# A change to a kernel

A Trainium2 kernel in raw Bass. Each change is traced through the code before it is run; then its result is given, and at the end why.

## The inputs

From the reference program:

~~~python
kernel_name = 'mk_xattn_ffn_d1_seqx_r4_fa3e8d'
~~~

The reference program's inputs, by name, type and shape:

~~~text
x: float32 [8, 256, 512]
fside_S2_0: float32 [256]
ctx_2048: float32 [8, 256, 512]
L0_xattn_k: float32 [32, 512]
L0_ffn_gate_w: float32 [8, 512]
L0_ffn_shared_wg: float32 [704, 512]
L0_ffn_shared_wu: float32 [704, 512]
L0_ffn_shared_wd: float32 [512, 704]
L0_ffn_exp_wg: float32 [8, 352, 512]
L0_ffn_exp_wu: float32 [8, 352, 512]
L0_ffn_exp_wd: float32 [8, 512, 352]
~~~

## The kernel

This version passes the check below. Parts that the changes do not touch are left out, as marked.

~~~python
from contextlib import ExitStack
import concourse.bass as bass
from concourse import mybir
ALU = mybir.AluOpType
ACT = mybir.ActivationFunctionType
AX_X = mybir.AxisListType.X
F32 = mybir.dt.float32
F16 = mybir.dt.float16
I32 = mybir.dt.int32
U32 = mybir.dt.uint32
P = 128
B, S, L = 8, 256, 512
NH = 8
H = S // NH
LB = L // P
HG = 8
G = H // HG
RG = HG * NH
TG = B * RG
Q = TG // P
T = B * S
COLS = B * NH * NH
E = 8
FF = 352
FK = -(-FF // P)
SFF = 704
SM = -(-SFF // P)
HALF = SFF % P
SH_GU = LB * 2 * SFF
SH_W = SH_GU + SM * L
SH_PIECE = 1024
SH_PIECES = -(-SH_W // SH_PIECE)
EX_W = 2 * LB * FF + FK * L
EX_PARTS = 4
EX_PIECE = EX_W // EX_PARTS
TILES = 2 * T // P + E - 1
# ... lines 37 to 42 stand in the diff
WS = 256.0
SLOTS = -(-TILES // RING) * RING
CONST_W = 4 * P + 20 + SLOTS + Q + 1
KREV = L + P
SPLITS = 3
DVE_LOWS = (0, 1, 3, 5, 7, 9, 11) + tuple(range(2 * HG - 2, H, 2))
DOWN_AT = SM
def xattn_moe(nc, x, ctx, ctx_hidden, skip, krev, gate_w, shared_w, expert_w, consts, table0, zeros, out):
    split_filters = nc.dram_tensor("split_filters", [H, 2 * KREV], F16).ap()
    filters = bass.AP(split_filters.tensor, 0, [[2 * KREV, H], [1, P], [KREV, 2], [1, L]])
    first_filter = bass.AP(krev.tensor, krev.offset, [[1, P], [1, L]])
# ... lines 54 to 61 stand in the diff
        def sem(name):
            return stack.enter_context(nc.semaphore(name))
        ps = stack.enter_context(nc.psum_tensor("banks", [P, 8, 512], F32))
        arena = sb("arena", [P, E * EX_W], F32)
        place = [0]
        def carve(words):
            place[0] += words
            return arena[:, place[0] - words:place[0]]
        kv = [carve(LB * COLS) for _ in range(2)]
        kvh = [carve(LB * COLS // 2).bitcast(F16) for _ in range(SPLITS)]
        kvl = [carve(LB * COLS // 2).bitcast(F16) for _ in range(SPLITS)]
# ... lines 73 to 75 left out
        filt_raw = carve(L).bitcast(F16)
        filt = [carve(L).bitcast(F16) for _ in range(2)]
        ctx_tok = carve(Q * L).rearrange("p (q l) -> p q l", q=Q)
        x_tok2 = carve(Q * L).rearrange("p (q l) -> p q l", q=Q)
        filt_all = prod[0:H, 0:KREV]
        filt_split = prod[0:H, KREV:2 * KREV].bitcast(F16)
        place[0] = E * EX_W - SH_W
        shared_gu = carve(SH_GU)
        shared_d = carve(SH_W - SH_GU)
        gu_h, gu_l = shared_gu[:, 0:SH_GU // 2].bitcast(F16), shared_gu[:, SH_GU // 2:SH_GU].bitcast(F16)
        d_n = SH_W - SH_GU
# ... lines 87 to 93 stand in the diff
        silu = sb("silu", [P, 512], F32)
        hm = sb("hm", [P, 512], F32)
        skipped = [hm, silu]
        hTh = sb("hTh", [P, SM, TG], F16)
        hTl = sb("hTl", [P, SM, TG], F16)
        stages = sb("stages", [P, 2 * EX_PIECE], F32)
        stage = [stages[:, 0:EX_PIECE], stages[:, EX_PIECE:2 * EX_PIECE],
                 x_tok[1].rearrange("p q l -> p (q l)")[:, 0:EX_PIECE], mixT[:, 0:EX_PIECE]]
        early = {1: 3 * EX_W, 2: 4 * EX_W, 4: 5 * EX_W}
        order = [0, 2, 1] + list(range(3, E))
        def raw_piece(e, c):
            if e in early:
                return arena[:, early[e] + c * EX_PIECE:early[e] + (c + 1) * EX_PIECE]
            return stage[c]
        def high_done(e, c):
# ... lines 109 to 117 stand in the diff
        minus_half = con[:, 4 * P + 8:4 * P + 12]
        first_row = con[:, 4 * P + 12:4 * P + 20]
# ... lines 120 to 122 left out
        tok_ids = sb("tok_ids", [P, Q], I32)
        skip_col = sb("skip_col", [P, G], F32)
        gate_raw = sb("gate_raw", [P, LB * E], F32)
        gate_h = sb("gate_h", [P, LB * E], F16)
        gate_l = sb("gate_l", [P, LB * E], F16)
# ... lines 128 to 137 left out
        picked = sb("picked", [P, Q + 1, E], F16)
        masks16 = sb("masks16", [P, 2 * P], F16)
        before16, ones16 = masks16[:, 0:P], masks16[:, P:2 * P]
        rank = sb("rank", [P, Q, E], F32)
# ... lines 142 to 148 stand in the diff
        next_row = sb("next_row", [P, E], F32)
        n_i = sb("n_i", [1, E], I32)
        n_f = sb("n_f", [1, E], F32)
        n_end = sb("n_end", [1, E], F32)
        pad_row = sb("pad_row", [P, E], I32)
        past, past_n = (mixT[0:1, EX_PIECE + i * SLOTS * E:EX_PIECE + (i + 1) * SLOTS * E]
                        .rearrange("p (t e) -> p t e", e=E) for i in range(2))
        t_start = mixT[0:1, EX_PIECE + 2 * SLOTS * E:EX_PIECE + 2 * SLOTS * E + SLOTS]
        t_exp = sb("t_exp", [1, SLOTS], F32)
        t_row = sb("t_row", [1, SLOTS], F32)
        tile_row = sb("tile_row", [1, SLOTS], I32)
        tile_w = sb("tile_w", [1, SLOTS], I32)
        tile_need = sb("tile_need", [1, SLOTS], I32)
        tile_prev = sb("tile_prev", [1, SLOTS], I32)
        turned_rows = xf.rearrange("p t a c -> p (t a c)").bitcast(F32)
        x2 = x_tok2.rearrange("p q l -> p (q l)")
        hidden = [t.rearrange("p m c -> p (m c)").bitcast(F32)[:, TG:TG + SH_PIECE] for t in (hTh, hTl)]
        shared_stage = [turned_rows[:, 0:SH_PIECE], turned_rows[:, SH_PIECE:2 * SH_PIECE],
                        x2[:, 0:SH_PIECE], x2[:, SH_PIECE:2 * SH_PIECE], stage[0][:, 0:SH_PIECE],
                        stage[1][:, 0:SH_PIECE], x2[:, 0:SH_PIECE], hidden[0], hidden[1]]
        ids = [sb(f"ids{i}", [P, 2], I32) for i in range(RING)]
        xg = [normed[:, i, :].bitcast(F16).rearrange("p (a t) -> p a t", t=P) for i in range(RING)]
        yg = [turned_rows[:, i * L:(i + 1) * L] for i in range(RING)]
        by_token, by_hidden = ([t[:, EX_PIECE + i * FK * P:EX_PIECE + (i + 1) * FK * P].bitcast(F16) for i in range(2)]
                               for t in (x_tok[1].rearrange("p q l -> p (q l)"), mixT))
        whole = (FK - 1) * P
        hm_tail = slice(FK * P - FF + whole, FK * P)
# ... lines 176 to 195 left out
        early_in = {e: [sem(f"early_in{e}{c}") for c in range(EX_PARTS)] for e in early}
        init_done = sem("init_done")
# ... lines 198 to 204 stand in the diff
        added = [sem(f"added{i}") for i in range(2)]
        kv_ready = sem("kv_ready")
# ... lines 207 to 225 left out
        xf_high = sem("xf_high")
        xf_low = sem("xf_low")
        xf_in = sem("xf_in")
# ... lines 229 to 233 left out
        pair_ready = sem("pair_ready")
# ... lines 235 to 288 left out
        def turn_bank(name, g, k):
            n = sum(len(list(turns_of(*w))) for w in turn_order[:turn_order.index((name, g))])
            return bank[6 + (n + k) % 2]
# ... lines 292 to 317 left out
        def shared_piece(i, down, gate_up):
            if i >= DOWN_AT:
                return down[:, (i - DOWN_AT) * SH_PIECE:(i - DOWN_AT + 1) * SH_PIECE]
# ... lines 321 to 328 left out
        pieces_after = [[divmod(i, EX_PARTS) for i in range(3 * EX_PARTS + sum(split_after[:m]),
                                                            3 * EX_PARTS + sum(split_after[:m + 1]))]
                        for m in range(SM)]
# ... lines 332 to 334 left out
        def _(sp):
# ... lines 336 to 342 left out
            def load_context(g):
                sp.wait_ge(skip_done, Q * g)
                load_rows(ctx_tok, ctx_rows[g], ctx_in[g])
# ... lines 346 to 351 left out
            def load_shared(i):
                if i == DOWN_AT:
                    sp.dma_start(shared_raw(i)[:, L:SH_PIECE], shared_w[:, L:SH_PIECE]).then_inc(shared_in[i], 16)
                    for copy in range(2):
                        sp.dma_start(shared_raw(i)[copy * HALF:(copy + 1) * HALF, 0:L], shared_w[0:HALF, 0:L]
                                     ).then_inc(shared_in[i], 16)
                    return
                if i >= DOWN_AT:
                    sp.dma_start(shared_raw(i), shared_w[:, (i - DOWN_AT) * SH_PIECE:(i - DOWN_AT + 1) * SH_PIECE]
                                 ).then_inc(shared_in[i], 16)
                    return
                for half in range(shared_loads(i)):
                    at = shared_w.offset + d_n + half * (SFF - HALF) + i * P
                    sp.dma_start(as_piece(shared_raw(i), i)[:, :, half, :],
                                 bass.AP(shared_w.tensor, at, [shared_w.ap[0], [2 * SFF, LB], [1, P]])
                                 ).then_inc(shared_in[i], 16)
            def load_piece(e, c):
                done = early_in[e][c] if e in early else stage_in[c]
                sp.dma_start(raw_piece(e, c), expert_w[bass.ds(e, 1), :, c * EX_PIECE:(c + 1) * EX_PIECE]
# ... lines 371 to 376 left out
            def turn_rows(g):
                if g > 0:
                    sp.wait_ge(gu_ready, SM * g)
# ... lines 380 to 386 stand in the diff
                    sp.dma_start(x_tok[0][b2 * RG:(b2 + 1) * RG, 2 * half:2 * half + 2, :],
                                 x_rows[0].rearrange("(q t) r l -> t r q l", t=2)[b2][:, 2 * half:2 * half + 2, :]
# ... lines 389 to 395 left out
            sp.dma_start(gate_raw[:], gate_w).then_inc(small_in, 16)
            load_rows(ctx_tok, ctx_rows[0], ctx_in[0])
# ... lines 398 to 405 stand in the diff
            load_shared(1)
            load_shared(2)
# ... lines 408 to 423 left out
            for g in range(1, G):
# ... lines 425 to 442 left out
                elif g == 2:
                    sp.wait_ge(base_stored, 32)
                    load_rows(x_tok[0], x_rows[3], x_in[3])
                for h in range(5, HG + 2):
                    if s0 + h < H:
# ... lines 448 to 454 stand in the diff
            load_piece(0, 2)
            sp.wait_ge(mix_done, H)
# ... lines 457 to 465 left out
            sp.wait_ge(rows_sent, 16 * 2 * Q * (G - 1))
            load_expert(4)
# ... lines 468 to 491 stand in the diff
            def turn_hidden(t, slot):
                if not isinstance(t, int) or t >= 2:
# ... lines 494 to 499 left out
                sp.dma_start(by_hidden[slot].rearrange("p (a t) -> p a t", t=P), by_token[slot], transpose=True
                             ).then_inc(hidden_in[slot], 16)
# ... lines 502 to 527 left out
            sp.wait_ge(init_done, 48)
# ... lines 529 to 531 left out
        def _(pool):
            def outer(s, tiles=None):
# ... lines 534 to 539 left out
                for lb in range(LB):
                    a = slice(lb * B, (lb + 1) * B)
                    nc.gpsimd.tensor_tensor(
                        kv[s % 2][:, lb * COLS:(lb + 1) * COLS].rearrange("p (b j i) -> p b j i", i=NH, j=NH),
                        v[:, a, None, :].to_broadcast(shape), c[:, a, :, None].to_broadcast(shape),
                        ALU.mult).then_inc(kv_ready, 1)
            def first_inverse_root(half):
                q = slice(2 * half, 2 * half + 2)
                pool.wait_ge(first_var, half + 1)
                nc.gpsimd.tensor_tensor(rstd[:, q], var_eps[:, q], minus_half[:, q], ALU.pow).then_inc(first_rstd, 1)
            def low_parts(s):
                if s not in DVE_LOWS:
                    pool.wait_ge(kvh_ready, s + Q)
                    for lb in range(LB):
                        c = slice(lb * COLS, (lb + 1) * COLS)
# ... lines 555 to 558 left out
                nc.gpsimd.tensor_tensor(rstd[:], var_eps[:], minus_half, ALU.pow).then_inc(rstd_ready, 1)
            def place(q, k):
                return bass.IndirectOffsetOnAxis(ap=row[:, q, k:k + 1], axis=0)
# ... lines 562 to 576 stand in the diff
                                        shared_piece(i, d_h, gu_h), ALU.subtract).then_inc(shared_l, 1)
            def expert_low(e, c):
                pool.wait_ge(piece_h, high_done(e, c))
                at, raw = e * (2 * EX_W) + c * EX_PIECE, raw_piece(e, c)
                for i in range(2):
                    w = slice(i * EX_PIECE // 2, (i + 1) * EX_PIECE // 2)
                    last = nc.gpsimd.tensor_tensor(experts[:, at + EX_W:at + EX_W + EX_PIECE][:, w], raw[:, w],
                                                   experts[:, at:at + EX_PIECE][:, w], ALU.subtract)
                last.then_inc(piece_l_pool, 1)
            pool.wait_ge(const_in, 16)
            first_inverse_root(0)
            first_inverse_root(1)
            pool.wait_ge(cT_in[0], 16)
            pool.wait_ge(tokT_done, Q)
# ... lines 591 to 593 left out
            for g in range(G):
                s0 = g * HG
                for h in range(HG):
# ... lines 597 to 599 left out
                        pool.wait_ge(cT_in[g + 1], 16)
                    if s0 + h + 2 < H:
# ... lines 602 to 609 stand in the diff
                        inverse_root(2 * g + 1)
                    for i in pieces_at.get((g, h), ()):
                        piece(i)
                if g == 0:
# ... lines 614 to 625 stand in the diff
                    pool.wait_ge(added[1 - slot % 2], other)
                pool.sem_inc(pool_passed, 1)
                if own is not None:
                    pool.wait_ge(added[slot % 2], own)
                pool.sem_inc(pool_passed, 1)
                pool.wait_ge(base_stored, 32 * G)
                nc.gpsimd.indirect_dma_start(
                    out=out, out_offset=bass.IndirectOffsetOnAxis(ap=ids[slot][:, 0:1], axis=0),
                    in_=yg[slot], in_offset=None, compute_op=ALU.add).then_inc(added[slot % 2], 16)
            def before_of(t):
                return pool.value_load(tile_prev[0:1, bass.ds(t, 1)], min_val=16, max_val=16 * TILES)
# ... lines 637 to 648 left out
        def _(pe):
# ... lines 650 to 680 left out
            def prepare(g, tiles=range(Q)):
                for q in tiles:
                    t = take()
                    pe.wait_ge(v_ready, Q * g + q + 1)
                    transpose_tile(t, lambda lb: normed[:, q, lb * P:(lb + 1) * P], tokT_ready)
# ... lines 686 to 693 left out
            def logits(g):
                turn[0] += Q
                t = take()
                pe.wait_ge(xf_in, 16 * Q * (g + 1))
# ... lines 698 to 713 left out
            def gate_up(g, m, banks=(GATE, UP), ahead=0):
                pe.wait_ge(hm_done, SM * g + m + 1 - ahead)
# ... lines 716 to 736 left out
            def down(g, q, first=0, end=SM):
                if q >= 2 and g < G - 1 and first == 0:
                    pe.wait_ge(base_ready, Q * g + q - 1)
                if q == 0:
                    pe.wait_ge(hm_done, SM * (g + 1) + (1 if g < G - 1 else 0))
                    pe.wait_ge(hl_ready, SM * (g + 1) - 1)
                    down_products(g, q, end=SM - 1)
                    pe.wait_ge(hl_ready, SM * (g + 1))
# ... lines 745 to 835 left out
            def tile_gate_up(t, slot, n, w):
                pe.wait_ge(rows_in[slot], 16 * n)
# ... lines 838 to 852 left out
            def tile_down(t, slot, n, w):
                if n is None:
                    pe.wait_ge(r_hl, t + 1)
                else:
                    pe.wait_ge(hidden_in[slot], 16 * n)
# ... lines 858 to 895 left out
        def _(act):
# ... lines 897 to 907 left out
            def first_filter_high():
                act.wait_ge(first_filt_in, 16)
                nc.scalar.activation(filt[0][:, 0:L].rearrange("p (t l) -> p t l", t=1),
                                     backward(filt_raw.bitcast(F32), 1), ACT.Copy, scale=WS).then_inc(first_filt_high, 1)
# ... lines 912 to 925 left out
            def layer_norm(src, done, tiles=range(Q)):
                for q in tiles:
                    nc.scalar.activation(normed[:, q, :], src[:, q, :], ACT.Identity, bias=shift[:, q:q + 1],
# ... lines 929 to 933 left out
            def turned(g, tiles=range(Q)):
                if g >= 2:
                    act.wait_ge(mix_done, HG * (g - 1))
                for q in tiles:
                    act.wait_ge(tokT_ready, Q * g + q + 1)
                    nc.scalar.copy(vT[g % 2].rearrange("p (a t) -> p a t", a=LB)[:, :, q * P:(q + 1) * P],
                                   turn_bank("prep", g, q).rearrange("p (a t) -> p a t", a=LB)
                                   ).then_inc(tokT_done, 1)
            def feed_norm(g):
# ... lines 943 to 956 stand in the diff
                                     ACT.Sigmoid, scale=1 / WS).then_inc(score_ready, 1)
            def gated(g, m, gate=GATE):
                act.wait_ge(gu_ready, SM * g + m + 1)
                p = slice(0, HALF if half_tile(m) else P)
                nc.scalar.activation(silu[p, :], gate[p, :], ACT.Silu, scale=1 / WS).then_inc(silu_ready, 1)
                act.wait_ge(hm_done, SM * g + m + 2)
                if g > 0:
                    act.wait_ge(down_ready, Q * g)
                elif m == 2:
                    act.wait_ge(shared_l, SH_PIECES)
                nc.scalar.copy(hTh[p, bass.ds(m, 1), :].rearrange("p o t -> p (o t)"), hm[p, :]).then_inc(hh_ready, 1)
            def expert(e, *parts):
                for c in parts or range(EX_PARTS):
                    high = experts[:, e * (2 * EX_W) + c * EX_PIECE:e * (2 * EX_W) + (c + 1) * EX_PIECE]
                    if e == 3 and c == 0:
                        act.wait_ge(piece_l_pool, EX_PARTS)
                    elif e == 4 and c == 0:
                        act.wait_ge(piece_l, low_count(2))
                    elif e == 5 and c == 0:
# ... lines 976 to 980 left out
                    nc.scalar.activation(high, raw_piece(e, c), ACT.Copy, scale=WS).then_inc(piece_h, 1)
            def expert_for_pool(e, c):
                act.wait_ge(early_in[e][c], 16)
                raw = raw_piece(e, c)
                at = e * (2 * EX_W) + c * EX_PIECE
                nc.scalar.activation(experts[:, at:at + EX_PIECE], raw, ACT.Copy, scale=WS)
                nc.scalar.activation(raw, raw, ACT.Copy, scale=WS).then_inc(piece_h, 1)
            def shared(i):
                act.wait_ge(shared_in[i], 16 * shared_loads(i))
                raw = shared_raw(i)
                nc.scalar.activation(shared_piece(i, d_h, gu_h), as_piece(raw, i), ACT.Copy, scale=WS)
                nc.scalar.activation(raw, raw, ACT.Copy, scale=WS).then_inc(piece_h, 1)
            act.wait_ge(filt_all_in, 16)
            nc.scalar.activation(filt_split[:, 0:KREV], filt_all, ACT.Copy, scale=WS).then_inc(filt_split_h, 1)
            nc.scalar.activation(filt_all, filt_all, ACT.Copy, scale=WS).then_inc(filt_split_h, 1)
# ... lines 996 to 1005 left out
            nc.scalar.activation(gate_h[:], gate_raw[:], ACT.Copy, scale=WS).then_inc(gate_split_h, 1)
# ... lines 1007 to 1067 left out
            def tile_silu(t):
                act.wait_ge(r_gate, t + 1)
                nc.scalar.activation(silu[:, 0:FF], bank[0][:, 0:FF], ACT.Silu, scale=1 / WS).then_inc(r_silu, 1)
            def tile_out(t, slot, n):
                act.wait_ge(ids_in[slot], 16 * n)
                act.wait_ge(r_down, t + 1)
                if n > 1 if isinstance(n, int) else True:
                    act.wait_ge(added[slot % 2], 16 * ((RING // 2) * (n - 2) + slot // 2 + 1))
                nc.scalar.activation(yg[slot], bank[4], ACT.Copy, scale=ids[slot][:, 1:2].bitcast(F32)
                                     ).then_inc(r_y, 1)
            def tile_high(t, slot, n):
                act.wait_ge(r_hm, t + 1)
                if not isinstance(n, int) or n > 0:
                    act.wait_ge(hidden_in[slot], 16 * n)
                nc.scalar.copy(by_token[slot][:, 0:FK * P], hm[:, 0:FK * P]).then_inc(r_hh, 1)
            def tile_turned_high(t, slot):
                act.wait_ge(r_hT, t - (TILES - TURNED_LAST) + 1)
                nc.scalar.copy(by_hidden[slot][:, 0:FK * P], bank[3][:, 0:FK * P]).then_inc(r_hh, 1)
# ... lines 1086 to 1108 left out
        def _(dve):
            steps = [0]
            def link(*ins):
                for i in ins:
                    i.then_inc(dve_step, 1)
                    steps[0] += 1
                dve.wait_ge(dve_step, steps[0])
# ... lines 1116 to 1125 left out
            def first_shift_by(half):
                q = slice(2 * half, 2 * half + 2)
                dve.wait_ge(first_rstd, half + 1)
                nc.vector.scalar_tensor_tensor(out=shift[:, q], in0=meanvar[:, q, 0], scalar=-1.0, in1=rstd[:, q],
                                               op0=ALU.mult, op1=ALU.mult).then_inc(first_shift, 1)
# ... lines 1131 to 1137 left out
            def first_outer(q):
# ... lines 1139 to 1145 left out
                for b in range(pairs_of):
                    a = slice(pairs_of * q + b, None, B)
                    last = nc.vector.tensor_tensor(to[:, :, b], v[:, :, b, None, :].to_broadcast(shape),
                                                   c[:, a, :, None].to_broadcast(shape), ALU.mult)
# ... lines 1150 to 1162 left out
            def products(s, h, g, blocks=range(LB)):
                if s > 0:
                    dve.wait_ge(mix_done, s)
                for n in blocks:
                    dve.wait_ge(conv_ready, LB * s + n + 1)
                    c = heads(cT[g % 2])[:, n * B:(n + 1) * B, h * NH:(h + 1) * NH]
                    nc.vector.tensor_tensor(
                        prod[:, n * COLS:(n + 1) * COLS].rearrange("p (b j i) -> p b j i", i=NH, j=NH),
                        bank[n].rearrange("p (b j i) -> p b j i", i=NH, j=NH),
                        c[:, :, None, :].to_broadcast([P, B, NH, NH]), ALU.mult).then_inc(prod_done, 1)
# ... lines 1173 to 1177 left out
            def tile_moments(src, tiles):
                link(*[nc.vector.bn_stats(stats[:, q, :], src[:, q, :]) for q in tiles])
            def moments(src, tiles=range(Q)):
                tile_moments(src, tiles)
                link(*[nc.vector.bn_aggr(meanvar[:, q, :], stats[:, q, :]) for q in range(Q)])
                nc.vector.tensor_scalar(var_eps[:], meanvar[:, :, 1], EPS, None, ALU.add).then_inc(var_ready, 1)
            def shift_by(done):
                nc.vector.scalar_tensor_tensor(out=shift[:], in0=meanvar[:, :, 0], scalar=-1.0, in1=rstd[:],
                                               op0=ALU.mult, op1=ALU.mult).then_inc(done, 1)
# ... lines 1187 to 1192 left out
            def skip_product(g, q):
                if q >= 2:
                    dve.wait_ge(skipsum_ready, Q * g + q - 1)
                if g > 0:
                    dve.wait_ge(hl_ready, SM * (g - 2) + 4 + q // 2 if g > 1 else 1 + q // 2)
                dve.wait_ge(v_ready, Q * g + q + 1)
                dve.wait_ge(ctx_in[g], 32)
                nc.vector.scalar_tensor_tensor(out=skipped[q % 2][:], in0=ctx_tok[:, q, :], scalar=skip_col[:, g:g + 1],
                                               in1=normed[:, q, :], op0=ALU.mult, op1=ALU.mult).then_inc(skip_ready, 1)
            def skip_term(g, q):
                dve.wait_ge(skipsum_ready, Q * g + q + 1)
                t, r = turn_bank("skip", g, q), x_tok[g % 3][:, q, :]
                link(nc.vector.tensor_tensor(t, t, ctx_tok[:, q, :], ALU.mult))
                nc.vector.tensor_tensor(r, t, r, ALU.add).then_inc(skip_done, 1)
            def feed_low(g, tiles=range(Q)):
# ... lines 1208 to 1214 stand in the diff
                link(*[nc.vector.max(top[:, q, :], score[:, q, :]) for q in range(Q)])
                link(*[nc.vector.max_index(topi[:, q, :], top[:, q, :], score[:, q, :]) for q in range(Q)])
                link(nc.vector.tensor_copy(topf[:], topi[:, :, 0:2]))
                shape = [P, Q, 2, E]
                for k in range(2):
# ... lines 1220 to 1222 left out
                    link(i)
                nc.vector.tensor_tensor(picked[:, 0:Q, :], onehot[:, :, 0, :], onehot[:, :, 1, :], ALU.add
                                        ).then_inc(picked_ready, 1)
# ... lines 1226 to 1232 stand in the diff
                                             next_row[:, None, :].to_broadcast([P, Q, E]), ALU.add))
                nc.vector.tensor_tensor(next_row[:], next_row[:], t[:, Q * E:(Q + 1) * E], ALU.add
                                        ).then_inc(rank_used, 1)
                for k in range(2):
                    i = nc.vector.tensor_tensor(rankhot[:, :, k, :], onehot[:, :, k, :], rank[:], ALU.mult)
                    link(i)
                link(nc.vector.tensor_reduce(rowf[:], rankhot[:], AX_X, ALU.add))
                link(nc.vector.tensor_copy(row[:], rowf[:]),
                     nc.vector.tensor_scalar(pad_row[:], next_row[:], part_no, None, ALU.add),
                     nc.vector.tensor_scalar(tok_ids[:], row_base, float(RG * g), None, ALU.add),
                     nc.vector.tensor_tensor(wsum[:], top[:, :, 0], top[:, :, 1], ALU.add))
# ... lines 1244 to 1252 stand in the diff
                link(nc.vector.tensor_scalar(n_i[:], n_f[:], float(P - 1), None, ALU.add))
                link(nc.vector.tensor_scalar(n_i[:], n_i[:], P.bit_length() - 1, None, ALU.arith_shift_right))
                link(nc.vector.tensor_copy(n_f[:], n_i[:]))
                link(nc.vector.tensor_tensor_scan(n_end[:], ones[0:1, 0:E], n_f[:], 0.0, ALU.mult, ALU.add))
                shape = [1, SLOTS, E]
                link(nc.vector.tensor_tensor(past[:], tile_no[:, :, None].to_broadcast(shape),
                                             n_end[:, None, :].to_broadcast(shape), ALU.is_ge))
                link(nc.vector.tensor_tensor(past_n[:], past[:], n_f[:, None, :].to_broadcast(shape), ALU.mult),
                     nc.vector.tensor_reduce(t_exp[:], past[:], AX_X, ALU.add))
                link(nc.vector.tensor_reduce(t_start, past_n[:], AX_X, ALU.add),
                     nc.vector.scalar_tensor_tensor(out=t_row[:], in0=t_exp[:], scalar=float(EROWS // P), in1=tile_no,
                                                    op0=ALU.mult, op1=ALU.add))
                link(nc.vector.tensor_tensor(t_row[:], t_row[:], t_start, ALU.subtract),
                     nc.vector.tensor_scalar(tile_w[:], t_exp[:], float(E - 1), float(2 * EX_W), ALU.min, ALU.mult))
                link(nc.vector.tensor_scalar(t_start, t_exp[:], float(E - 1), None, ALU.min),
                     nc.vector.tensor_scalar(tile_prev[:], tile_no, 1.0, None, ALU.add))
                follows = slice(1, SLOTS)
                link(nc.vector.tensor_scalar(tile_need[:], t_start, 1.0, float(EX_PARTS), ALU.max, ALU.mult),
                     nc.vector.tensor_tensor(t_exp[:, follows], t_exp[:, follows], t_start[:, 0:SLOTS - 1], ALU.is_equal),
                     nc.vector.tensor_scalar(tile_prev[:], tile_prev[:], 1, None, ALU.arith_shift_right))
                link(nc.vector.tensor_copy(t_start, tile_prev[:]))
                link(nc.vector.tensor_tensor(t_start[:, follows], t_start[:, follows], t_exp[:, follows], ALU.subtract))
                link(nc.vector.tensor_scalar(tile_prev[:], t_start, 16.0, None, ALU.mult))
                nc.vector.tensor_scalar(tile_row[:], t_row[:], float(E * EROWS // P), float(P), ALU.min, ALU.mult
                                        ).then_inc(tiles_ready, 1)
            def gated(g, m, up=UP):
                dve.wait_ge(silu_ready, SM * g + m + 1)
                if not isinstance(m, int) or SM * g + m > 0:
                    dve.wait_ge(hl_ready, SM * g + m)
                p = slice(0, HALF if half_tile(m) else P)
                if half_tile(m):
                    up = GATE[HALF:2 * HALF, :]
                nc.vector.scalar_tensor_tensor(out=hm[p, :], in0=up, scalar=1 / WS, in1=silu[p, :], op0=ALU.mult,
                                               op1=ALU.mult).then_inc(hm_done, 1)
                dve.wait_ge(hh_ready, SM * g + m + 1)
                one = "p o t -> p (o t)"
                low = hTh[HALF:2 * HALF, 0:1, :] if half_tile(m) else hTl[p, bass.ds(m, 1), :]
                nc.vector.tensor_tensor(low.rearrange(one), hm[p, :], hTh[p, bass.ds(m, 1), :].rearrange(one), ALU.subtract
                                        ).then_inc(hl_ready, 1)
            def add_shared(g, q):
                dve.wait_ge(down_ready, Q * g + q + 1)
                r = x_tok[g % 3][:, q, :]
                nc.vector.scalar_tensor_tensor(out=r, in0=down_bank(g, q), scalar=1 / WS, in1=r, op0=ALU.mult,
                                               op1=ALU.add).then_inc(base_ready, 1)
            def mixed(g):
                for q in range(Q):
# ... lines 1299 to 1305 left out
                    nc.vector.scalar_tensor_tensor(out=r, in0=turn_bank("out", g, q), scalar=1 / WS, in1=r,
                                                   op0=ALU.mult, op1=ALU.add).then_inc(x1_done, 1)
# ... lines 1308 to 1312 left out
            def expert_piece(e, c):
                at = e * (2 * EX_W) + c * EX_PIECE
                dve.wait_ge(piece_h, high_done(e, c))
                nc.vector.scalar_tensor_tensor(
                    out=experts[:, bass.ds(at + EX_W, EX_PIECE)], in0=raw_piece(e, c), scalar=WS,
                    in1=experts[:, bass.ds(at, EX_PIECE)], op0=ALU.mult, op1=ALU.subtract).then_inc(piece_l, 1)
# ... lines 1319 to 1349 left out
            for h in range(1, HG):
# ... lines 1351 to 1358 left out
                elif h == 3:
                    dve.wait_ge(gate_split_h, 1)
                    nc.vector.scalar_tensor_tensor(out=gate_l[:], in0=gate_raw[:], scalar=WS, in1=gate_h[:],
                                                   op0=ALU.mult, op1=ALU.subtract).then_inc(gate_split_l, 1)
# ... lines 1363 to 1440 left out
            ups = (UP, bank[1])
            for m in range(SM):
# ... lines 1443 to 1452 stand in the diff
            add_shared(G - 1, 1)
            for e, c in pieces_last[2:]:
                expert(e, c)
            def tile_gated(t):
# ... lines 1457 to 1460 left out
                nc.vector.scalar_tensor_tensor(out=hm[:, 0:whole], in0=bank[1][:, 0:whole], scalar=1 / WS,
                                               in1=silu[:, 0:whole], op0=ALU.mult, op1=ALU.mult)
                nc.vector.scalar_tensor_tensor(out=hm[:, hm_tail], in0=bank[1][:, whole:FF], scalar=1 / WS,
                                               in1=silu[:, whole:FF], op0=ALU.mult, op1=ALU.mult).then_inc(r_hm, 1)
            def tile_low(t, slot):
                dve.wait_ge(r_hm, t + 1)
                dve.wait_ge(r_hh, t + 1)
                nc.vector.tensor_tensor(by_token[slot][:, FK * P:2 * FK * P], hm[:, 0:FK * P],
                                        by_token[slot][:, 0:FK * P], ALU.subtract).then_inc(r_hl, 1)
            def tile_turned_low(t, slot):
                dve.wait_ge(r_hh, t + 1)
                nc.vector.tensor_tensor(by_hidden[slot][:, FK * P:2 * FK * P], bank[3][:, 0:FK * P],
                                        by_hidden[slot][:, 0:FK * P], ALU.subtract).then_inc(r_hl, 1)
            nc.vector.tensor_scalar(hm[:, whole:FK * P - FF + whole], iota8[:, 0:1].to_broadcast([P, FK * P - FF]),
                                    0.0, None, ALU.mult)
# ... lines 1476 to 1492 left out
def constants():
    import numpy as np
    con = np.zeros((P, CONST_W), np.float32)
# ... lines 1496 to 1503 left out
    con[:, c + 12:c + 20] = np.arange(E) * EROWS
# ... lines 1505 to 1507 left out
    table = np.zeros((TROWS, 2), np.int32)
    table[:, 0] = T + np.arange(TROWS) % P
    return con, table, np.zeros((P, L), np.float32)
def kernel(x, fside_S2_0, ctx_2048, L0_xattn_k, L0_ffn_gate_w, L0_ffn_shared_wg, L0_ffn_shared_wu, L0_ffn_shared_wd,
# ... lines 1512 to 1524 left out
    con, table, zeros = constants()
# ... lines 1526 to 1550 left out
~~~

## The check

Each version is built for the chip and then run in the instruction-level simulator with its race detector on. The run must end, and the outputs must be finite and agree with the reference within bounds. A version can fail by a data race, a semaphore race, a deadlock, NaN or inf, wrong values, a read of memory that it has not written, or a refusal by the build. The simulator fills memory that was never written with NaN and refuses most reads of bytes that still belong to an earlier tile.

## Change 1, to the kernel above

~~~diff
--- before.py
+++ after.py
@@ -37,6 +37,8 @@
 TURNED_LAST = 2
 EROWS = T + P
 TROWS = E * EROWS + P
+ROW_W = 2 * L + 16
+SLOT = slice(L, L + 2)
 RING = 4
 EPS = 1e-5
 ROUTE_SCALE = 2.5
@@ -54,8 +56,8 @@
     x_rows = x.rearrange("b (g r) l -> g b r l", r=RG)
     ctx_rows = ctx.rearrange("b (g r) l -> g b r l", r=RG)
     out_rows = out[0:T, :].rearrange("(b g r) l -> g b r l", b=B, g=G)
-    pair_rows = nc.dram_tensor("pair_rows", [TROWS, 2 * L], F16).ap()
-    table = nc.dram_tensor("pair_table", [TROWS, 2], I32).ap()
+    pair_words = nc.dram_tensor("pair_rows", [TROWS, ROW_W // 2], I32).ap()
+    pair_rows = pair_words.bitcast(F16)
     with ExitStack() as stack:
         def sb(name, shape, dt):
             return stack.enter_context(nc.sbuf_tensor(name, shape, dt))
@@ -87,7 +89,8 @@
         d_h, d_l = shared_d[:, 0:d_n // 2].bitcast(F16), shared_d[:, d_n // 2:d_n].bitcast(F16)
         experts = arena[:, :].bitcast(F16)
         x_tok = [sb(f"x_tok{i}", [P, Q, L], F32) for i in range(2)] + [x_tok2]
-        normed = sb("normed", [P, Q, L], F32)
+        normed_rows = sb("normed", [P, Q * ROW_W // 2], F32)
+        normed = normed_rows[:, 0:Q * L].rearrange("p (q l) -> p q l", q=Q)
         mixT = sb("mixT", [P, LB * TG], F32)
         xf = sb("xf", [P, 2, LB, TG], F16)
         xfh, xfl = xf[:, 0], xf[:, 1]
@@ -109,9 +112,10 @@
             return SH_PIECES + order.index(e) * EX_PARTS + c + 1
         def low_count(e):
             return EX_PARTS * (e if e > 1 else 1)
-        kept = [b.bitcast(F16).rearrange("p (q t l) -> p q t l", q=Q, t=2)
-                for b in (stages[:, 0:Q * L], stages[:, 0:Q * L], ctx_tok.rearrange("p q l -> p (q l)"),
-                          normed.rearrange("p q l -> p (q l)"))]
+        kept_in = [stages[:, 0:Q * ROW_W // 2]] * (G - 1) + [normed_rows[:, :]]
+        kept = [b.bitcast(F16).rearrange("p (q w) -> p q w", q=Q) for b in kept_in]
+        kept_words = [b.bitcast(I32).rearrange("p (q w) -> p q w", q=Q) for b in kept_in]
+        first_slot = [b.rearrange("p (q w) -> p q w", q=Q)[:, :, L:L + 2] for b in kept_in]
         con = sb("con", [P, CONST_W], F32)
         ident, block8, before, ones = (con[:, i * P:(i + 1) * P] for i in range(4))
         iota8 = con[:, 4 * P:4 * P + 8]
@@ -142,7 +146,7 @@
         rankhot = sb("rankhot", [P, Q, 2, E], F32)
         rowf = sb("rowf", [P, Q, 2], F32)
         row = sb("row", [P, Q, 2], I32)
-        pair = sb("pair", [P, Q, 2, 2], I32)
+        second_slot = sb("second_slot", [P, Q, 2], F32)
         wsum = sb("wsum", [P, Q], F32)
         winv = sb("winv", [P, Q], F32)
         wtop = sb("wtop", [P, Q, 2], F32)
@@ -198,7 +202,7 @@
         base_stored = sem("base_stored")
         rows_sent = sem("rows_sent")
         pads_sent = sem("pads_sent")
-        pairs_stored = sem("pairs_stored")
+        slots_moved = sem("slots_moved")
         ids_in = [sem(f"ids_in{i}") for i in range(RING)]
         rows_in = [sem(f"rows_in{i}") for i in range(RING)]
         hidden_in = [sem(f"hidden_in{i}") for i in range(2)]
@@ -380,7 +384,7 @@
                 for q in range(Q):
                     sp.wait_ge(xf_low, Q * g + q + 1)
                     sp.dma_start(xf[:, :, :, q * P:(q + 1) * P].rearrange("p t a c -> p (t a) c"),
-                                 kept[g][:, q].rearrange("p t l -> p (t l)"), transpose=True).then_inc(xf_in, 16)
+                                 kept[g][:, q, 0:2 * L], transpose=True).then_inc(xf_in, 16)
             sp.dma_start(filt_all, krev).then_inc(filt_all_in, 16)
             for half in range(2):
                 for b2 in range(2):
@@ -398,8 +402,8 @@
             sp.wait_ge(filt_stored, 16)
             load_filter(1)
             load_rows(x_tok[1], x_rows[1], x_in[1])
-            sp.dma_start(table, table0).then_inc(init_done, 16)
-            sp.dma_start(pair_rows[E * EROWS:TROWS, :], zeros.bitcast(F16)).then_inc(init_done, 16)
+            sp.dma_start(pair_words[E * EROWS:TROWS, SLOT], table0[0:P, :]).then_inc(init_done, 16)
+            sp.dma_start(pair_rows[E * EROWS:TROWS, 0:2 * L], zeros.bitcast(F16)).then_inc(init_done, 16)
             sp.dma_start(out[T:T + P, :], zeros).then_inc(init_done, 16)
             load_hidden(1)
             load_shared(0)
@@ -448,7 +452,7 @@
                         load_filter(s0 + h)
                     if g == 1 and h == HG - 1:
                         load_context(2)
-            sp.wait_ge(rows_sent, 16 * 2 * Q * 2)
+            sp.wait_ge(rows_sent, 16 * 2 * Q * (G - 1))
             load_piece(0, 0)
             load_piece(0, 1)
             sp.wait_ge(base_stored, 32 * 2)
@@ -468,24 +472,24 @@
             sp.wait_ge(pair_ready, G)
             for e in range(E):
                 r = sp.value_load(pad_row[0:1, e:e + 1], min_val=0, max_val=TROWS - P)
-                sp.dma_start(pair_rows[bass.ds(r, P), :], kept[G - 1][:, 0].rearrange("p t l -> p (t l)")
-                             ).then_inc(pads_sent, 16)
+                sp.dma_start(pair_rows[bass.ds(r, P), 0:2 * L], kept[G - 1][:, 0, 0:2 * L]).then_inc(pads_sent, 16)
+                sp.dma_start(pair_words[bass.ds(r, P), SLOT], table0[0:P, :]).then_inc(pads_sent, 16)
             load_expert(5)
             def row_of(t):
                 return sp.value_load(tile_row[0:1, bass.ds(t, 1)], min_val=0, max_val=TROWS - P)
             def load_tile(t, slot):
-                sp.dma_start(xg[slot], pair_rows[bass.ds(row_of(t), P), :], transpose=True).then_inc(rows_in[slot], 16)
+                sp.dma_start(xg[slot], pair_rows[bass.ds(row_of(t), P), 0:2 * L], transpose=True
+                             ).then_inc(rows_in[slot], 16)
             def load_ids(t, slot):
-                sp.dma_start(ids[slot][:], table[bass.ds(row_of(t), P), :]).then_inc(ids_in[slot], 16)
+                sp.dma_start(ids[slot][:], pair_words[bass.ds(row_of(t), P), SLOT]).then_inc(ids_in[slot], 16)
             sp.wait_ge(tiles_ready, 1)
-            sp.wait_ge(pads_sent, 16 * E)
+            sp.wait_ge(pads_sent, 16 * 2 * E)
             sp.wait_ge(rows_sent, 16 * 2 * Q * G)
             load_tile(0, 0)
             load_tile(1, 1)
             load_expert(6)
             load_tile(2, 2)
             load_tile(3, 3)
-            sp.wait_ge(pairs_stored, 16 * 2 * Q * G)
             for t in range(RING):
                 load_ids(t, t)
             load_expert(E - 1)
@@ -562,15 +566,15 @@
             def send_rows(g):
                 pool.wait_ge(pair_ready, g + 1)
                 pool.wait_ge(xf_low, Q * (g + 1))
-                for q in range(Q):
-                    for k in range(2):
-                        nc.gpsimd.indirect_dma_start(out=pair_rows, out_offset=place(q, k), in_=kept[g][:, q].rearrange("p t l -> p (t l)"),
+                for k in range(2):
+                    if k == 1:
+                        pool.wait_ge(rows_sent, 16 * Q * (2 * g + 1))
+                        nc.gpsimd.tensor_copy(first_slot[g].bitcast(I32), second_slot[:].bitcast(I32)
+                                              ).then_inc(slots_moved, 1)
+                        pool.wait_ge(slots_moved, g + 1)
+                    for q in range(Q):
+                        nc.gpsimd.indirect_dma_start(out=pair_words, out_offset=place(q, k), in_=kept_words[g][:, q],
                                                      in_offset=None).then_inc(rows_sent, 16)
-            def send_pairs():
-                for q in range(Q):
-                    for k in range(2):
-                        nc.gpsimd.indirect_dma_start(out=table, out_offset=place(q, k), in_=pair[:, q, k, :],
-                                                     in_offset=None).then_inc(pairs_stored, 16)
             def piece(i):
                 pool.wait_ge(piece_h, i + 1)
                 nc.gpsimd.tensor_tensor(shared_piece(i, d_l, gu_l), as_piece(shared_raw(i), i),
@@ -602,8 +606,6 @@
                         outer(s0 + h + 2)
                     if g == 0 and h == 2:
                         inverse_root(1)
-                    elif h == 0 and g >= 2:
-                        send_pairs()
                     elif g > 0 and h == 1:
                         inverse_root(2 * g)
                     elif 0 < g < G - 1 and h == 4:
@@ -614,12 +616,10 @@
                     pool.wait_ge(init_done, 48)
                 else:
                     send_rows(g - 1)
-            send_pairs()
             inverse_root(2 * G - 1)
             for c in range(EX_PARTS):
                 expert_low(1, c)
             send_rows(G - 1)
-            send_pairs()
             def add_tile(t, slot, own, other):
                 pool.wait_ge(r_y, t + 1)
                 if other is not None:
@@ -943,14 +943,14 @@
                 act.wait_ge(shift_ready, g + 1)
                 if g == 0:
                     act.wait_ge(shared_l, 6)
-                elif g == 1:
-                    act.wait_ge(rows_sent, 16 * 2 * Q)
+                elif g < G - 1:
+                    act.wait_ge(rows_sent, 16 * 2 * Q * g)
                 for q in range(Q):
                     if q >= 2:
                         act.wait_ge(xf_low, Q * g + q - 1)
                     x, by = x_tok[g % 3][:, q, :], dict(bias=shift[:, q:q + 1], scale=rstd[:, q:q + 1])
                     nc.scalar.activation(turn_bank("feed", g, q), x, ACT.Identity, **by).then_inc(xf_ready, 1)
-                    nc.scalar.activation(kept[g][:, q, 0, :], x, ACT.Identity, **by).then_inc(xf_high, 1)
+                    nc.scalar.activation(kept[g][:, q, 0:L], x, ACT.Identity, **by).then_inc(xf_high, 1)
             def scores(g):
                 act.wait_ge(logit_ready, g + 1)
                 nc.scalar.activation(score[:], turn_bank("xf", g, 0)[:, 0:Q * E].rearrange("p (q e) -> p q e", e=E),
@@ -1208,7 +1208,7 @@
                 for q in tiles:
                     dve.wait_ge(xf_ready, Q * g + q + 1)
                     dve.wait_ge(xf_high, Q * g + q + 1)
-                    nc.vector.tensor_tensor(kept[g][:, q, 1, :], turn_bank("feed", g, q), kept[g][:, q, 0, :],
+                    nc.vector.tensor_tensor(kept[g][:, q, L:2 * L], turn_bank("feed", g, q), kept[g][:, q, 0:L],
                                             ALU.subtract).then_inc(xf_low, 1)
             def pick(g):
                 dve.wait_ge(score_ready, g + 1)
@@ -1226,7 +1226,6 @@
             def pairs(g):
                 t = turn_bank("rank", g, 0)
                 if g > 0:
-                    dve.wait_ge(pairs_stored, 16 * 2 * Q * g)
                     dve.wait_ge(rows_sent, 16 * 2 * Q * g)
                 dve.wait_ge(rank_ready, g + 1)
                 link(nc.vector.tensor_tensor(rank[:], t[:, 0:Q * E].rearrange("p (q e) -> p q e", e=E),
@@ -1244,9 +1243,10 @@
                 link(nc.vector.tensor_scalar(wsum[:], wsum[:], 1e-20, None, ALU.add))
                 link(nc.vector.reciprocal(winv[:], wsum[:]))
                 link(nc.vector.tensor_tensor(wtop[:], top[:, :, 0:2], winv[:, :, None].to_broadcast([P, Q, 2]), ALU.mult))
-                link(nc.vector.tensor_scalar(pair[:, :, :, 1].bitcast(F32), wtop[:], ROUTE_SCALE / WS, None, ALU.mult),
-                     nc.vector.tensor_copy(pair[:, :, 0, 0], tok_ids[:]))
-                nc.vector.tensor_copy(pair[:, :, 1, 0], tok_ids[:]).then_inc(pair_ready, 1)
+                slots = (first_slot[g], second_slot[:])
+                link(*[nc.vector.tensor_scalar(slots[k][:, :, 1], wtop[:, :, k], ROUTE_SCALE / WS, None, ALU.mult)
+                       for k in range(2)], nc.vector.tensor_copy(slots[0][:, :, 0].bitcast(I32), tok_ids[:]))
+                nc.vector.tensor_copy(slots[1][:, :, 0].bitcast(I32), tok_ids[:]).then_inc(pair_ready, 1)
             def tile_table():
                 dve.wait_ge(rank_used, G)
                 link(nc.vector.tensor_tensor(n_f[:], next_row[0:1, :], first_row[0:1, :], ALU.subtract))
@@ -1443,10 +1443,10 @@
                 gated(G - 1, m, ups[m % 2])
                 if m == 0:
                     pairs(G - 1)
+                if m == SM - 1:
+                    tile_table()
                 for e, c in pieces_after[m]:
                     expert(e, c)
-                if m == 3:
-                    tile_table()
             for e, c in pieces_last[0:2]:
                 expert(e, c)
             add_shared(G - 1, 0)
~~~

### Trace

1. Hunks in order.
- `ROW_W = 1040` fp16 (520 words), `SLOT` = words 512:514.
- `pair_rows` becomes a view of I32 `pair_words` [TROWS, 520]; `table` goes.
- `normed` becomes the first 2048 words of `normed_rows` [P, 2080].
- `kept[0..2]` all lie in `stages[:, 0:2080]` (kept[2] was `ctx_tok`), `kept[3]` in `normed_rows`; new views `kept_words`, `first_slot`.
- `pair` becomes `second_slot` [P,4,2]; `pairs_stored` becomes `slots_moved`.
- `turn_rows` transposes `kept[g][:, q, 0:2L]`.
- Init fills the slot columns of the dummy rows only.
- The wait before `load_piece(0, 0)` rises from 256 to 384.
- Pads: two DMAs per expert, `pads_sent` 256; `load_tile` and `load_ids` read column slices; the `pairs_stored` wait goes.
- `send_rows`: k outer, with a GpSimd copy of the slot between rounds; three `send_pairs` calls go.
- `feed_norm` waits `rows_sent >= 128*g` for g = 1, 2; new slices in `feed_norm` and `feed_low`.
- `pairs` drops a wait and writes the slots; `tile_table` moves from m = 3 to m = 5.

2. Numbers. H=32, G=4, RG=64, TG=512, Q=4, L=512, SM=6, EX_W=4352, EX_PIECE=1088. `stages` holds 2176 words and 4×520 = 2080 fits. SBUF changes by +128 B (`normed`) and −32 B (`pair` 64 B to `second_slot` 32 B), too small to need a sum. Row q of a kept buffer: high in words 520q..+256, low up to +512, slot at +512 and +513, tail at +514..+519.

3. `rows_sent` and `slots_moved`. Each group issues 8 DMAs, 128 counts. The inner wait `16*Q*(2g+1)` is 64, 192, 320, 448. Can later increments fill it early? At that point GpSimd has issued only 8g+4 scatters, so the value is the total of everything issued, and the k=1 scatters come after the wait. `slots_moved` takes one increment per group and is waited at g+1 by the same engine, which orders the copy before the k=1 scatters. The outside waits at 128g are met only when all of group g−1 has landed, because group g's scatters need `pair_ready >= g+1`, which follows `dve.wait_ge(rows_sent, 128g)`. The semaphore counts hold.

4. Slot writes. VectorE writes `first_slot[g]` and `second_slot` in `pairs(g)` after `rows_sent >= 128g`. That covers the previous scatters out of `stages` and the GpSimd read of `second_slot`, which precedes its k=1 scatters. `link` completes three writes, the fourth carries `pair_ready`, and `send_rows` waits on it. The operands are fp32 and I32 at 4-byte offsets in SBUF, legal for VectorE and GpSimd. The copy reads and writes the same partitions, so no Q7 core reads another core's lanes.

5. kept[2] in `stages`. `feed_norm(2)` waits for 256, so group 1's scatters are done. The transposes of kept[1] are done too: `logits(1)` waits on `xf_in`, and `pair_ready` follows from it. `load_piece(0, 0)` overwrites `stage[0]` after 384, once group 2 has been sent. Can that wait close a cycle? `send_rows(2)` stands at the end of the g=3 loop on GpSimd and needs `pair_ready >= 3`. The SP lines after the wait load pieces of expert 0, then wait `mix_done >= H`, and a later printed line already waits for 384. Where `turn_rows(2)` is called is left out (lines 425 to 442, 457 to 465), so no cycle can be shown.

6. The scatter now reads `kept_words[g][:, q]`, all 520 words. Who writes words 514..519 of each row under that name? ScalarE writes fp16 0:512, VectorE fp16 512:1024 and words 512:514. No added line writes the tail.
- g=0..2, `stages`: tails at 514–519, 1034–1039, 1554–1559, 2074–2079. `shared_stage[4]` is `stage[0][:, 0:1024]` and `shared_stage[5]` is words 1088..2112; `feed_norm(0)` waits `shared_l >= 6`, so both were loaded. That covers the tails of q=0, 2 and 3. The tail of q=1, words 1034–1039, lies in the gap 1024..1087. Expert pieces fill 0..1087, but `load_piece(0, 0)` comes after `rows_sent >= 384`. No printed line writes words 1034–1039 earlier.
- g=3, `normed_rows`: `layer_norm` writes words 0..2047. Row 3 spans 1560..2079; its low half reaches 2071, its slot is 2072–2073, and 2074–2079 are new bytes of a tensor whose only other view, `normed`, stops at 2048. `xg[i]` are slices of `normed`. Nothing can have written these words.
So `send_rows(0)`, k=0, q=1 reads six unwritten words per partition, and `send_rows(3)`, q=3 does so in any case. In the passing version the scatter read exactly the 1024 fp16 that were written.

7. Where do those words go? They land in columns 514..519 of `pair_words`. `load_tile` reads fp16 0:1024 and `load_ids` reads `SLOT`, so no output depends on them. The move is an I32 copy with no arithmetic, so the NaN fill never reaches a result. The fault is the read itself, which the check lists as a failure.

8. DRAM coverage without `table`. Rows inside a tile are either token rows, with the slot written by the scatter, or pad rows: 128 rows from `next_row[e]`, whose slot now comes from `table0[0:P]` (ids T..T+127, weight 0). An expert's last tile ends at most 127 rows past its count, inside the pad. Unused tiles clamp to row E·EROWS, filled at init; `init_done` still totals 48. `load_ids` follows `pads_sent >= 256` and `rows_sent >= 512`, which replace `pairs_stored`. Pad rows start at the final `next_row`, disjoint from scattered rows. The two pad DMAs write different columns.

9. Do the pad DMAs race with the GpSimd copy? They read `kept[3][:, 0, 0:2L]`, words 0..511; the copy writes 512–513 of each row. The bytes are disjoint. The transposes also stop at fp16 1024.

10. kept[3] against `normed`. The rows are shifted by 8 words per q within the same tensor, and `feed_norm(3)` begins at word 0 as before. The lines that free `normed` for it are left out. `load_tile` overwrites `xg` after `pads_sent` and `rows_sent >= 512`, so it is ordered.

11. Removed waits. `send_pairs` carried none. `tile_table` at m=5 runs after `pairs(3)` and writes `mixT` words from 1088 up, outside `stage[3]` (0..1087); `tiles_ready` arrives later. SP waits on it after `load_expert(5)`, with `load_expert(6)` behind it. VectorE pieces before m=5 must need only experts up to 5. `pieces_after` starts at index 12, expert 3, but `split_after` is left out; the old position needed the same property through m=3, and m=4 cannot be checked.

12. DMA shapes. The slot DMAs move 8-byte runs, 128 descriptors, and the transposes read 1024 contiguous fp16 per row at a pitch of 2080 B with 128 rows. The SBUF transposed destinations are unchanged. The Trainium skill, "DMA: Bandwidth & Descriptors", asks for a 2-byte dtype and an SBUF destination, and both hold.

13. Weighing. Semaphores, slot ordering and DRAM coverage close on printed lines. The cycles in steps 5 and 11 stay unproven. The one fault that occurs on every schedule is step 6: the widened scatter reads the six tail words, first in `stages` 1034–1039 during `send_rows(0)`, and at the latest in `normed_rows` 2074–2079. The values never reach an output, so a pass remains if that read goes unreported. The forecast is a read of memory never written.

Verdict before the run: it reads memory that it has not written, or goes out of bounds (chance of passing: 40 in 100).

### Result

The version read memory that it had not written, or went out of bounds.

~~~text
RuntimeError: Attempt to read data for sbuf tensor stages (id: 16) accessed memory that's partially uninitialized
~~~

## Trying a fix

Step 6 found it: `stages` is the message's tensor, and `kept_words[g][:, q]` includes unwritten tail words. One correction: `SH_GU` is 5632 words, so piece 5 likely loads only 512, leaving 2074–2079 unwritten too. All four tails need writes, in `normed_rows` as well.

~~~diff
--- before.py
+++ after.py
@@ -117,4 +117,5 @@
         kept_words = [b.bitcast(I32).rearrange("p (q w) -> p q w", q=Q) for b in kept_in]
         first_slot = [b.rearrange("p (q w) -> p q w", q=Q)[:, :, L:L + 2] for b in kept_in]
+        row_tail = [b.rearrange("p (q w) -> p q w", q=Q)[:, :, L + 2:ROW_W // 2] for b in kept_in]
         con = sb("con", [P, CONST_W], F32)
         ident, block8, before, ones = (con[:, i * P:(i + 1) * P] for i in range(4))
@@ -946,4 +947,5 @@
                 elif g < G - 1:
                     act.wait_ge(rows_sent, 16 * 2 * Q * g)
+                nc.scalar.copy(row_tail[g], x_tok[g % 3][:, :, 0:ROW_W // 2 - L - 2])
                 for q in range(Q):
                     if q >= 2:
~~~

After the waits that free the buffer, ScalarE copies six finite words of `x_tok` into each tail. Its later `xf_high` increments cover the copy, and `xf_low` carries that order to the scatters. No space or semaphore count changes. The copy reaches all four rows before the first `xf_low` wait, so `normed` must be free by `shift_ready`. The unproven waits of steps 5 and 11 remain the larger risk. Chance of passing: 77 in 100.

The patched version passed the check.

The run confirms that writing the tails suffices; the patched version was not run on a chip. It gives the scatter written words to read, without a new wait. No output depends on those words, so the patch only quiets the check. "All four tails need writes" is false: step 6's loads already cover q = 0, 2 and 3. The guess that piece 5 loads 512 words is not borne out: `hTh[HALF:2*HALF, 0:1, :]` and the doubled `0:L` load at `DOWN_AT` place the half tile at m = 0. The short piece is then piece 0, and 512 + 5 × 1024 gives the 5632 words. `shared_loads` and `shared_raw` are left out. The copies for g = 1 and 2 only rewrite written tails; `normed_rows` needed only row 3.

## Why change 1 failed

The rule comes from the check: every word that a DMA like this scatter reads from SBUF must have been written, whether or not anything uses it later. Before the change each scatter row was exactly the 1024 fp16 that `feed_norm` and `feed_low` write, so the earlier contents of the buffer did not matter. By the code only the checker objects to the padding, since `load_tile` and `load_ids` leave those columns alone; the chip was not run.

The trace in hindsight. Step 6 decided it. Its tails at 514, 1034, 1554 and 2074 and the gap 1024..1087 recount correctly. Its coverage of the tails of q = 0, 2 and 3 in `stages` rests on `shared_raw`, which is left out. The failing run did not reach its second place, `normed_rows` words 2074..2079; the patched version writes those too. Step 13 left open whether an unused read is reported, and the message shows that it is. Steps 5, 10 and 11 rested on left-out call sites and on `split_after`. The patched version keeps those waits and the moved `tile_table`, and no cycle or race arose there in the simulator.

To carry over. When a DMA source row is widened with padding, list for every row of every backing buffer who writes each added word before the first read, counting earlier tenants of the buffer by their exact ranges. Padding that no consumer uses is still read by the transfer.
